# A change to a kernel

A Trainium2 kernel in raw Bass. Each change is traced through the code before it is run; then its result is given, and at the end why.

## The inputs

The reference program's inputs, by name, type and shape:

~~~text
x: float32 [6250, 256]
src: int32 [100000]
dst: int32 [100000]
edge_attr_16: float32 [100000, 16]
edge_attr_4: float32 [100000, 4]
L0_gnn_W_n: float32 [256, 256]
L0_gnn_attn_l: float32 [8, 32, 4]
L0_gnn_attn_r: float32 [8, 32, 4]
L0_gnn_attn_m: float32 [8, 16, 4]
L1_gnn_pW0: float32 [256, 256]
L1_gnn_pb0: float32 [256]
L1_gnn_lW0: float32 [256, 256]
L1_gnn_lb0: float32 [256]
L1_gnn_rW0: float32 [256, 256]
L1_gnn_pW1: float32 [256, 256]
L1_gnn_pb1: float32 [256]
L1_gnn_lW1: float32 [256, 256]
L1_gnn_lb1: float32 [256]
L1_gnn_rW1: float32 [256, 256]
L1_gnn_pW2: float32 [256, 256]
L1_gnn_pb2: float32 [256]
L1_gnn_lW2: float32 [256, 256]
L1_gnn_lb2: float32 [256]
L1_gnn_rW2: float32 [256, 256]
L1_gnn_ln_w: float32 [256]
L1_gnn_ln_b: float32 [256]
~~~

## The kernel

This version passes the check below. Parts that the changes do not touch are left out, as marked.

~~~python
import numpy as np
import concourse.bass as bass
from concourse import mybir
from contextlib import ExitStack
from itertools import count
fp32 = mybir.dt.float32
int32 = mybir.dt.int32
uint8 = mybir.dt.uint8
ALU = mybir.AluOpType
ACT = mybir.ActivationFunctionType
AX = mybir.AxisListType
P = 128
N, E, D = 6250, 100000, 256
HEADS, HD, KINDS, FEATS = 8, 32, 4, 16
LAYERS = 3
BLOCKS = -(-N // P)
# ... lines 17 to 65 left out
ZEROS = 476
ZERO_STORES = 14
# ... lines 68 to 91 left out
class Count:
    def __init__(self, sem, buffers):
        self.sem, self.buffers = sem, buffers
    def done(self, n):
        return self.buffers + n + 1
    def free(self, n):
        return n + 1
# ... lines 99 to 104 left out
        sem = nc.alloc_semaphore(f"{name}_{key}")
# ... lines 106 to 120 left out
def prepare(nc, m, a):
    stack, block, s = phase(nc, "prepare", zeroed=0, iota=0, dv=0, weights=None, left_in=None, right_in=None, edge_weights=None, indices=None, others=None, pairs=None,
                            x0=None, x1=None, x2=None, x3=None, x4=None, x5=None, x6=None, put0=None, put1=None,
                            tr_w=0, wt_done=0, fold=0, folded=0, stats=0, mv=0, sqrt=0, rstd=0, shift=0, h=0, trans=0, ht=0,
                            mm=0, evac=0, sides=0, blank=0, conv=0, flag=0, flag_far=0, odd=0,
# ... lines 126 to 136 left out
    with stack:
        @block.gpsimd
        def _(pool):
# ... lines 140 to 143 left out
            pool.wait_ge(s["zeroed"].sem, 1)
# ... lines 145 to 199 left out
        def _(sp):
            def load(out, in_):
                sp.dma_start(out, in_).then_inc(s["others"], 16)
            def load_rows(g):
                rows = x_g[g:g + 1].rearrange("o p j d -> (o p) j d")
                sp.dma_start(m.root[:, g * GROUP:(g + 1) * GROUP, :], rows).then_inc(s[f"x{g}"], 16)
            def load_layer(l):
                for half, w in ((0, f"L1_gnn_pW{l}"), (1, f"L1_gnn_rW{l}")):
                    load(m.w_pr[:, l, :, half * D:(half + 1) * D], a[w].rearrange("(k p) n -> p k n", p=P))
                for half, w in ((0, f"L1_gnn_pb{l}"), (1, f"L1_gnn_lb{l}")):
                    load(m.bias[:, l, half * D:(half + 1) * D], a[w][None, :].to_broadcast([P, D]))
                load(m.w_l[:, l], a[f"L1_gnn_lW{l}"].rearrange("(k p) n -> p k n", p=P))
            def store(g, first, end):
                at = g * GROUP
                sp.wait_ge(s["evac"].sem, s["evac"].done(at + end - 1))
# ... lines 215 to 234 left out
        def _(act):
            act.wait_ge(s["zeroed"].sem, 1)
# ... lines 237 to 239 left out
            def root_of(g):
# ... lines 241 to 243 left out
                nc.scalar.activation(m.std[:, g, :], m.mv[:, g, :, 1], ACT.Sqrt, bias=m.eps_ln[:, 0:1]).then_inc(s["sqrt"].sem, 1)
            def normed(n):
# ... lines 246 to 248 left out
                nc.scalar.activation(m.root[:, n, :], m.root[:, n, :], ACT.Relu,
                                     bias=m.shift[:, g, j:j + 1], scale=m.rstd[:, g, j:j + 1]).then_inc(s["h"].sem, 1)
            def turned(q):
# ... lines 252 to 254 left out
                nc.scalar.activation(m.node_hT[:, q % 3, 0:pair_cols(q)], m.ps[:, q % 3, 0:pair_cols(q)],
                                     ACT.Copy).then_inc(s["ht"].sem, 1)
            def sides(n):
                act.wait_ge(s["evac"].sem, s["evac"].done(n))
                rows_free(act, n)
                nc.scalar.activation(m.node_rows[:, n // GROUP % 2, n % GROUP, WIDE:ROW + 32], product(n)[:, D:D + 64],
                                     ACT.Copy).then_inc(s["sides"].sem, 1)
# ... lines 262 to 275 left out
        def _(dve):
            def statistics(n):
# ... lines 278 to 280 left out
                nc.vector.bn_stats(m.node_bn[:, g, j, :], m.root[:, n, :]).then_inc(s["stats"].sem, 1)
# ... lines 282 to 291 left out
            def evacuate(n):
# ... lines 293 to 296 left out
                nc.vector.tensor_copy(m.node_rows[:, n // GROUP % 2, n % GROUP, 0:WIDE].rearrange("p (h c) -> p h c", c=HW)[:, :, 0:HD],
                                      product(n)[:, 0:D].rearrange("p (h c) -> p h c", c=HD)).then_inc(s["evac"].sem, 1)
# ... lines 299 to 371 left out
            nc.vector.memset(m.attn_diag[:], 0.0).then_inc(s["zeroed"].sem, 1)
# ... lines 373 to 418 left out
        def _(pe):
            def turn(q):
                if q >= 3:
                    pe.wait_ge(s["ht"].sem, s["ht"].done(q - 3))
                for n in range(2 * q, min(2 * q + 2, BLOCKS)):
                    pe.wait_ge(s["h"].sem, s["h"].done(n))
                    for k in range(2):
                        at = (n % 2 * 2 + k) * P
                        last = nc.tensor.transpose(m.ps[:, q % 3, at:at + P], m.root[:, n, k * P:(k + 1) * P], m.ident[:])
                last.then_inc(s["trans"].sem, 1)
            def multiply(n):
                q, at = divmod(n, 2)
                pe.wait_ge(s["ht"].sem, s["ht"].done(q))
# ... lines 432 to 483 left out
    counted, before = s["counted"].sem, 5 * r - 2 if r else 0
# ... lines 485 to 511 left out
NODE_SEMS = dict(htrans=1, ht=1, proj=1, evac=1, relu=0, put=None, put_free=1)
# ... lines 513 to 530 left out
        last = nc.tensor.transpose(m.ps[:, bank, k * P:(k + 1) * P], rows[:, k * P:(k + 1) * P], m.ident[:])
    return last
def project_transposed(nc, act, m, s, n):
    act.wait_ge(s["htrans"].sem, s["htrans"].done(n))
    act.wait_ge(s["proj"].sem, s["proj"].free(n))
    nc.scalar.activation(m.b_hT[:], m.ps[:, 4, 0:D], ACT.Copy).then_inc(s["ht"].sem, 1)
def project_relu(nc, act, m, s, n):
    act.wait_ge(s["evac"].sem, s["evac"].done(n))
    nc.scalar.activation(m.b_msg[:], m.b_msg[:], ACT.Relu).then_inc(s["relu"].sem, 1)
def project_transpose(nc, pe, m, s, n):
    pe.wait_ge(s["h"].sem, s["h"].done(n))
    pe.wait_ge(s["ht"].sem, s["ht"].free(n))
    transpose_block(nc, m, 4, m.b_h).then_inc(s["htrans"].sem, 1)
def project_multiply(nc, pe, m, s, l, n):
    pe.wait_ge(s["ht"].sem, s["ht"].done(n))
    pe.wait_ge(s["evac"].sem, s["evac"].free(n))
    for k in range(2):
        last = nc.tensor.matmul(m.ps[:, 5, :], m.b_hT[:, k * P:(k + 1) * P], m.w_pr[:, l, k, :], start=(k == 0), stop=(k == 1))
    last.then_inc(s["proj"].sem, 1)
def project_bias(nc, dve, m, s, l, n):
    dve.wait_ge(s["proj"].sem, s["proj"].done(n))
    dve.wait_ge(s["put_free"].sem, s["put_free"].free(n))
    nc.vector.tensor_tensor(m.b_msg[:], m.ps[:, 5, 0:D], m.bias[:, l, 0:D], ALU.add)
    nc.vector.tensor_tensor(of_block(m.root, n), m.ps[:, 5, D:2 * D], m.bias[:, l, D:2 * D], ALU.add).then_inc(s["evac"].sem, 1)
def project_store(sp, m, s, table, n):
    sp.wait_ge(s["relu"].sem, s["relu"].done(n))
    sp.dma_start(block_rows(table, n), m.b_msg[:]).then_inc(s["put"], 16)
# ... lines 558 to 569 left out
def norm_sqrt(nc, act, m, s, n):
    act.wait_ge(s["mv"].sem, s["mv"].done(n))
    nc.scalar.activation(m.b_std[:], m.b_mv[:, 1:2], ACT.Sqrt, bias=m.eps_ln[:, 0:1]).then_inc(s["std"].sem, 1)
def norm_apply(nc, act, m, s, rows, func, n):
    act.wait_ge(s["shift"].sem, s["shift"].done(n))
    act.wait_ge(s["h_free"].sem, s["h_free"].free(n))
    nc.scalar.activation(m.b_h[:], rows, func, bias=m.b_shift[:, 0:1], scale=m.b_rstd[:, 0:1]).then_inc(s["h"].sem, 1)
# ... lines 577 to 590 left out
        last = nc.vector.scalar_tensor_tensor(y, cube, 1.5, y, ALU.add, ALU.mult)
        last.then_inc(newton if i + 2 < NEWTON else s["inv_norm"].sem, 1)
class AttentionNodes:
    sems = dict(NODE_SEMS, **NORM_SEMS, sums=None, floors=0, recips=0, norm=1, x1=1, x1_put=None, x1_free=1, h=1)
    @staticmethod
    def sync(nc, sp, m, a, s):
        def first(n):
            pass
        def second(n):
            if there(n + 1):
                sp.wait_ge(s["x1"].sem, s["x1"].free(n + 1))
                sp.dma_start(m.b_sums[:, 0:SUMC], block_rows(m.sums, n + 1)).then_inc(s["sums"], 16)
                sp.dma_start(m.b_x[:], block_rows(a["x"], n + 1)).then_inc(s["sums"], 16)
            if there(n):
                sp.wait_ge(s["x1"].sem, s["x1"].done(n))
                sp.dma_start(block_rows(m.x1, n), m.b_o[:]).then_inc(s["x1_put"], 16)
# ... lines 607 to 624 left out
    def vector(nc, dve, m, s):
# ... lines 626 to 628 left out
        def second(n):
# ... lines 630 to 638 left out
            nc.vector.reciprocal(m.inv_deg[:, bass.ds(n, 1)], m.b_degree[:])
            nc.vector.reciprocal(m.b_weight[:], m.b_weight[:]).then_inc(s["recips"].sem, 1)
            dve.wait_ge(s["recips"].sem, s["recips"].done(n))
            dve.wait_ge(s["x1_free"].sem, s["x1_free"].free(n))
            dve.wait_ge(s["h"].sem, s["h"].free(n))
            nc.vector.tensor_tensor(m.b_o[:].rearrange("p (h c) -> p h c", c=HD), heads[:, :, 0:HD],
                                    m.b_weight[:, :, None].to_broadcast([P, HEADS, HD]), ALU.mult).then_inc(s["norm"].sem, 1)
            dve.wait_ge(s["norm"].sem, s["norm"].done(n))
            nc.vector.tensor_tensor(m.b_o[:], m.b_o[:], m.b_x[:], ALU.add).then_inc(s["x1"].sem, 1)
            hold(dve, s["x1"].sem, s["x1"].done(n))
            norm_statistics(nc, dve, m, s, m.b_o[:], n)
        return first, second
    @staticmethod
    def scalar(nc, act, m, s):
        def first(n):
            if there(n - 1):
                norm_apply(nc, act, m, dict(s, h_free=s["htrans"]), m.b_o[:], ACT.Relu, n - 1)
# ... lines 656 to 663 left out
class LayerNodes:
# ... lines 665 to 671 left out
    def sync(self, nc, sp, m, a, s):
# ... lines 673 to 681 left out
        def second(n):
            if there(n + 1):
                sp.wait_ge(s["atrans"].sem, s["atrans"].free(n + 1))
# ... lines 685 to 689 left out
    def tensor(self, nc, pe, m, s):
        def first(n):
            if not self.final and there(n - 1):
                project_transpose(nc, pe, m, s, n - 1)
            if there(n):
                pe.wait_ge(s["agg"], 16 * n + 16)
                pe.wait_ge(s["at"].sem, s["at"].free(n))
                transpose_block(nc, m, 0, m.b_sums).then_inc(s["atrans"].sem, 1)
        def second(n):
            if there(n):
                pe.wait_ge(s["at"].sem, s["at"].done(n))
                pe.wait_ge(s["o"].sem, s["o"].free(n))
# ... lines 702 to 708 left out
    def vector(self, nc, dve, m, s):
# ... lines 710 to 712 left out
        def second(n):
            if there(n):
                dve.wait_ge(s["lmm"].sem, s["lmm"].done(n))
                nc.vector.scalar_tensor_tensor(m.b_o[:], m.ps[:, 2, 0:D], m.inv_deg[:, bass.ds(n, 1)], of_block(m.root, n),
# ... lines 717 to 723 left out
            if self.final:
                dve.wait_ge(s["inv_norm"].sem, s["inv_norm"].done(n))
                nc.vector.tensor_scalar(m.b_ey[:], m.b_o[:], m.b_inv_norm[:, 0:1], None, ALU.mult).then_inc(s["y"].sem, 1)
# ... lines 727 to 737 left out
    def scalar(self, nc, act, m, s):
        def first(n):
# ... lines 740 to 743 left out
            if there(n):
                act.wait_ge(s["atrans"].sem, s["atrans"].done(n))
                act.wait_ge(s["lmm"].sem, s["lmm"].free(n))
                nc.scalar.activation(m.b_aT[:], m.ps[:, 0, 0:D], ACT.Copy).then_inc(s["at"].sem, 1)
        def second(n):
            if there(n):
                act.wait_ge(s["o"].sem, s["o"].done(n))
                nc.scalar.activation(m.b_ey[:], m.b_o[:], ACT.Square, accum_out=m.b_norm2[:, 0:1]).then_inc(s["norm2"].sem, 1)
                if not self.final:
                    act.wait_ge(s["inv_norm"].sem, s["inv_norm"].done(n))
                    act.wait_ge(s["htrans"].sem, s["htrans"].free(n))
                    nc.scalar.activation(m.b_h[:], m.b_o[:], ACT.Silu, scale=m.b_inv_norm[:, 0:1]).then_inc(s["h"].sem, 1)
# ... lines 756 to 760 left out
    stack, block, s = phase(nc, name, **nodes.sems)
# ... lines 762 to 807 left out
class Sweep:
    def __init__(self, l):
        self.l, self.final = l, l == LAYERS - 1
        self.chunk0 = l * WORK
        self.slot0 = l * BLOCKS
        self.step0 = l * STEPS
        self.pass0 = l * PASSES
    def block(self, i):
        return ORDER[i]
# ... lines 817 to 825 left out
        for q in range(WORK):
            chunk(q)
        for i in range(BLOCKS - 1, BLOCKS + 2):
            first(i)
            second(i)
def quad_tiles(v):
    q, r = divmod(v % (WORK * DEPTH), DEPTH)
    return chunk_tiles(q)[r::DEPTH]
def lanes_of(q):
    return -(-len(chunk_tiles(q)) // DEPTH)
def landed(v):
    return 16 * sum(len(quad_tiles(x)) for x in range(v % QUADS, v + 1, QUADS))
def ring_pieces(at, cols):
    pieces = []
    while cols > 0:
        some = min(cols, TURNED - at % TURNED)
        pieces.append((at % TURNED, some))
        at, cols = at + some, cols - some
    return pieces
def pair_runs(x):
    first, second = 2 * x % STEPS % BLOCKS, (2 * x + 1) % STEPS % BLOCKS
    return [(0, first, 2)] if second else [(0, first, 1), (1, second, 1)]
def pair_landed(x):
    return 16 * sum(len(pair_runs(y)) for y in range(x % HELD_PAIRS, x + 1, HELD_PAIRS))
def layers(nc, m, a):
    stack, block, s = phase(nc, "layers", rows0=None, rows1=None, rows2=None, rows3=None, rows4=None, rows5=None, rows6=None,
                            rows7=None, rows8=None, rows9=None, placed=0,
                            consts=0, places=None, onehot=0, summed=2, kept=2, flipped=2, merged=1,
                            small0=None, small1=None, pair0=None, pair1=None, pair2=None, pair3=None,
                            cast=0, streamed=0, turned=1,
# ... lines 856 to 862 stand in the diff
        if l:
            for parity in range(2):
                eng.wait_ge(s[f"put{parity}"], 16 * ((BLOCKS * l + 1 - parity) // 2))
    def message_free(eng, u):
        if u >= 2:
            eng.wait_ge(s[f"put{u % 2}"], 16 * (u // 2))
    with stack:
        @block.gpsimd
        def _(pool):
            for w in sweeps:
                table_done(pool, w.l)
                for v in range(w.chunk0 * DEPTH, (w.chunk0 + WORK) * DEPTH):
                    k = v % QUADS
                    if v >= QUADS:
                        pool.wait_ge(s["summed"].sem, s["summed"].done((v - QUADS) // DEPTH))
                    for j, t in enumerate(quad_tiles(v)):
                        pool.indirect_dma_start(m.quad_ring[:, k, j, :], None, m.tables[w.l],
                                                bass.IndirectOffsetOnAxis(ap=m.src[:, t:t + 1], axis=0)).then_inc(s[f"rows{k}"], 16)
        @block.sync
        def _(sp):
            def bunch(g):
                if g >= LAYERS * STEPS // BUNCH:
                    return
                if g >= BUNCHES:
                    sp.wait_ge(s["cast"].sem, s["cast"].done((g - BUNCHES + 1) * BUNCH - 1))
                d = g * BUNCH % STEPS
                j, part = d % BLOCKS, d // BLOCKS
                sp.dma_start(m.a_small[:, g % BUNCHES, :, 0:PASS_COLS[part]],
                             m.adj[j * P:(j + BUNCH) * P, PASS_AT[part]:PASS_AT[part] + PASS_COLS[part]].rearrange("(j p) d -> p j d", p=P)
                             ).then_inc(s[f"small{g % BUNCHES}"], 16)
# ... lines 893 to 903 left out
            def x1_in(w, i):
# ... lines 905 to 908 left out
                else:
                    sp.wait_ge(s["htrans"].sem, s["htrans"].done(w.slot0 - 1))
                sp.dma_start(final_x[i % 2], block_rows(m.x1, w.block(i))).then_inc(s[f"kept{i % 2}"], 16)
            def second(w, i):
                if w.final:
                    if w.there(i - 1):
                        sp.wait_ge(s["out"].sem, s["out"].done(i - 1))
                        sp.dma_start(block_rows(a["out"], w.block(i - 1)), m.l_msg[:, (i - 1) % 2, :]).then_inc(s[f"saved{(i - 1) % 2}"], 16)
                    x1_in(w, i + 1)
                elif w.there(i - 2):
                    u = w.slot0 + i - 2
                    sp.wait_ge(s["relu"].sem, s["relu"].done(u))
                    sp.dma_start(block_rows(m.tables[w.l + 1], w.block(i - 2)), m.l_msg[:, u % 2, :]).then_inc(s[f"put{u % 2}"], 16)
# ... lines 922 to 942 left out
        def _(pe):
            def sweep_step(w, d):
# ... lines 945 to 948 left out
                if j == 0:
                    pe.wait_ge(s["turned"].sem, s["turned"].free(w.pass0 + d // BLOCKS))
                for half in range(2):
                    last = nc.tensor.matmul(m.ps[:, 2 + half, 0:cols], m.m_rows[:, u % HELD_ROWS, half * P:(half + 1) * P], m.a_rows[:, k, 0:cols],
                                            start=(j == 0), stop=(j == BLOCKS - 1))
                last.then_inc(s["streamed"].sem, 1)
            def flip(w, q):
                u, rows = w.chunk0 + q, lanes_of(q) * LANE
                pe.wait_ge(s["kept"].sem, s["kept"].done(u))
                pe.wait_ge(s["placed"].sem, s["placed"].done(u))
                pe.wait_ge(s["merged"].sem, s["merged"].free(u))
                for k in range(2):
                    last = nc.tensor.matmul(m.ps[:, 1, k * VIEW:(k + 1) * VIEW], m.kept_sums[0:rows, u % 2, k * P:(k + 1) * P],
                                            m.lane_put[0:rows, u % 2, :], start=True, stop=True)
                last.then_inc(s["flipped"].sem, 1)
            def turn(w, i):
                if w.final or not w.there(i):
                    return
                u = w.slot0 + i
                pe.wait_ge(s["h"].sem, s["h"].done(u))
                pe.wait_ge(s["ht"].sem, s["ht"].free(u))
                transpose_block(nc, m, 4, m.b_h).then_inc(s["htrans"].sem, 1)
            def combine(w, i, q=None):
                if not w.there(i):
                    return
                n = w.block(i)
                if w.dense(i):
                    pe.wait_ge(s["turned"].sem, s["turned"].done(w.pass0 + part_of(n * P)))
                    at = n * P - PASS_AT[part_of(n * P)]
                    sides = [m.agg_t[:, k, at:at + P] for k in range(2)]
# ... lines 979 to 986 stand in the diff
            def project(w, i):
                if w.final or not w.there(i):
                    return
                u = w.slot0 + i
# ... lines 991 to 997 stand in the diff
                combine(w, i)
                project(w, i - 1)
            for w in sweeps:
                done = 0
                while done < DENSE_EARLY:
                    sweep_step(w, done)
                    done += 1
                def chunk(q):
                    u, i = w.chunk0 + q, w.slot_at(q)
                    def sums(r):
                        v = u * DEPTH + r
                        pe.wait_ge(s[f"rows{v % QUADS}"], landed(v))
                        for j in range(len(quad_tiles(v))):
                            final = r == DEPTH - 1 or j >= len(quad_tiles(v + 1))
                            last = nc.tensor.matmul(m.ps[j * LANE:(j + 1) * LANE, 6 + u % 2, 0:D], m.lane_hot[:, u % 2, j * DEPTH + r, :],
                                                    m.quad_ring[:, v % QUADS, j, :], start=(r == 0), stop=final)
                        if r == DEPTH - 1:
                            last.then_inc(s["summed"].sem, 1)
                    def dense(end):
                        nonlocal done
                        while done < end:
                            sweep_step(w, done)
                            done += 1
                    def node():
                        if i is not None:
                            turn(w, i - 1)
                            dense((done + steps_done(q) + 1) // 2)
                            combine(w, i, q)
                        dense(steps_done(q))
# ... lines 1027 to 1032 left out
                    pe.wait_ge(s["kept"].sem, s["kept"].free(u))
# ... lines 1034 to 1045 left out
        def _(dve):
            def compare(w, q):
                u, tiles = w.chunk0 + q, chunk_tiles(q)
                dve.wait_ge(s["summed"].sem, s["summed"].free(u))
                at = tiles[0] - FIRST_TILE
                nc.vector.tensor_tensor(m.lane_hot[:, u % 2, 0:len(tiles), :], m.iota_row[:, None, 0:LANE].to_broadcast([P, len(tiles), LANE]),
                                        m.dst_at[:, at:at + len(tiles)][:, :, None].to_broadcast([P, len(tiles), LANE]),
                                        ALU.is_equal).then_inc(s["onehot"].sem, 1)
            def put_at(w, q):
                u = w.chunk0 + q
                if u >= 2:
                    dve.wait_ge(s["flipped"].sem, s["flipped"].done(u - 2))
                nc.vector.tensor_scalar(m.lane_put[:, u % 2, :], m.iota_row[:], m.lane_at[:, q:q + 1], None,
                                        ALU.is_equal).then_inc(s["placed"].sem, 1)
            def merge(w, q):
                u, base = w.chunk0 + q, window_base(q)
                again = 2 * MARGIN if q else 0
                fresh = min(window_cols(q), BLOCKS * P - base) - again
                sides = m.ps[:, 1, 0:2 * VIEW].rearrange("p (k n) -> p k n", k=2)
                dve.wait_ge(s["flipped"].sem, s["flipped"].done(u))
                if u:
                    dve.wait_ge(s["merged"].sem, s["merged"].done(u - 1))
                leaving = (base + again + fresh - 1) // P - TURNED // P
                if leaving >= DENSE_BLOCKS:
                    dve.wait_ge(s["lmm"].sem, s["lmm"].done(w.slot0 + ORDER.index(leaving)))
                elif w.l:
                    dve.wait_ge(s["lmm"].sem, s["lmm"].done(w.slot0 - 1))
                done = 0
                for start, cols, add in [(*x, True) for x in ring_pieces(base, again)] + [(*x, False) for x in ring_pieces(base + again, fresh)]:
                    here, new = m.turned_sums[:, :, start:start + cols], sides[:, :, done:done + cols]
                    last = nc.vector.tensor_tensor(here, here, new, ALU.add) if add else nc.vector.tensor_copy(here, new)
                    done += cols
# ... lines 1078 to 1095 stand in the diff
                    return
                dve.wait_ge(s["norm2"].sem, s["norm2"].done(u))
                nc.vector.tensor_scalar(m.b_norm2[:], m.b_norm2[:], NORM_EPS * NORM_EPS, None, ALU.max).then_inc(s["floor"].sem, 1)
                dve.wait_ge(s["floor"].sem, s["floor"].done(u))
                inverse_sqrt(nc, dve, m, s, u)
            def finish(w, i):
                u, x, y = w.slot0 + i, final_x[i % 2], m.l_msg[:, i % 2, :]
                mean, var = m.b_mv[:, 0:1], m.b_mv[:, 1:2]
                dve.wait_ge(s["o"].sem, s["o"].done(u))
                norm_statistics(nc, dve, m, s, m.b_o[:], i)
                dve.wait_ge(s["mv"].sem, s["mv"].done(i))
                nc.vector.scalar_tensor_tensor(m.b_degree[:], mean, mean, var, ALU.mult, ALU.add).then_inc(s["square"].sem, 1)
                dve.wait_ge(s["square"].sem, s["square"].done(i))
                nc.vector.tensor_scalar(m.b_degree[:], m.b_degree[:], float(D), NORM_EPS * NORM_EPS, ALU.mult, ALU.max).then_inc(s["length"].sem, 1)
                dve.wait_ge(s["length"].sem, s["length"].done(i))
                nc.vector.scalar_tensor_tensor(m.b_norm2[:], m.b_degree[:], LN_EPS, var, ALU.mult, ALU.add).then_inc(s["floor"].sem, 1)
                dve.wait_ge(s["floor"].sem, s["floor"].done(u))
                inverse_sqrt(nc, dve, m, s, u)
                dve.wait_ge(s["inv_norm"].sem, s["inv_norm"].done(u))
                nc.vector.scalar_tensor_tensor(m.b_shift[:], mean, -1.0, m.b_inv_norm[:], ALU.mult, ALU.mult).then_inc(s["shift"].sem, 1)
                dve.wait_ge(s[f"kept{i % 2}"], 16 * (i // 2 + 1))
                nc.vector.tensor_tensor(x, x, m.ln_b[:], ALU.add).then_inc(s["biased"].sem, 1)
                dve.wait_ge(s["h"].sem, s["h"].done(u))
                nc.vector.tensor_tensor(y, y, m.ln_w[:], ALU.mult).then_inc(s["scaled"].sem, 1)
                dve.wait_ge(s["scaled"].sem, s["scaled"].done(i))
                dve.wait_ge(s["biased"].sem, s["biased"].done(i))
                nc.vector.tensor_tensor(y, y, x, ALU.add).then_inc(s["out"].sem, 1)
            dve.wait_ge(s["places"], 16)
            for w in sweeps:
                compare(w, 0)
                put_at(w, 0)
                def chunk(q):
                    i = w.slot_at(q)
                    if q + 1 < WORK:
                        compare(w, q + 1)
                    if q:
                        merge(w, q - 1)
                    if q + 1 < WORK:
                        put_at(w, q + 1)
                    if i is not None:
                        first(w, i)
                        second(w, i)
                def late(i):
                    if i == BLOCKS - 1:
                        merge(w, WORK - 1)
                    first(w, i)
                w.walk(chunk, late, lambda i: second(w, i))
        @block.scalar
        def _(act):
            def keep(w, q):
                u = w.chunk0 + q
                act.wait_ge(s["summed"].sem, s["summed"].done(u))
                act.wait_ge(s["flipped"].sem, s["flipped"].free(u))
                rows = lanes_of(q) * LANE
                nc.scalar.activation(m.kept_sums[0:rows, u % 2, :], m.ps[0:rows, 6 + u % 2, 0:D], ACT.Copy).then_inc(s["kept"].sem, 1)
            def first(w, i):
                if w.final:
                    return
# ... lines 1154 to 1161 stand in the diff
                    nc.scalar.activation(m.l_msg[:, u % 2, :], m.l_msg[:, u % 2, :], ACT.Relu).then_inc(s["relu"].sem, 1)
            def second(w, i):
                if not w.there(i):
                    return
                u = w.slot0 + i
                if not w.final:
                    act.wait_ge(s["o"].sem, s["o"].done(u))
                    nc.scalar.activation(m.b_ey[:], m.b_o[:], ACT.Square, accum_out=m.b_norm2[:, 0:1]).then_inc(s["norm2"].sem, 1)
                    act.wait_ge(s["inv_norm"].sem, s["inv_norm"].done(u))
                    act.wait_ge(s["htrans"].sem, s["htrans"].free(u))
                    nc.scalar.activation(m.b_h[:], m.b_o[:], ACT.Silu, scale=m.b_inv_norm[:, 0:1]).then_inc(s["h"].sem, 1)
                    return
                act.wait_ge(s["shift"].sem, s["shift"].done(i))
                if i >= 2:
                    act.wait_ge(s[f"saved{i % 2}"], 16 * (i // 2))
                else:
                    for parity in range(2):
                        act.wait_ge(s[f"put{parity}"], 16 * ((w.slot0 + 1 - parity) // 2))
                nc.scalar.activation(m.l_msg[:, i % 2, :], m.b_o[:], ACT.Identity, bias=m.b_shift[:, 0:1],
                                     scale=m.b_inv_norm[:, 0:1]).then_inc(s["h"].sem, 1)
            def turn(w, part):
                act.wait_ge(s["streamed"].sem, s["streamed"].done(w.step0 + (part + 1) * BLOCKS - 1))
                used = w.slot0 + (ORDER.index(PASS_AT[part] // P - 1) if part else ORDER.index(DENSE_BLOCKS - 1) - BLOCKS)
                if used >= 0:
                    act.wait_ge(s["lmm"].sem, s["lmm"].done(used))
                cols = PASS_COLS[part]
                for k in range(2):
                    last = nc.scalar.activation(m.agg_t[:, k, 0:cols], m.ps[:, 2 + k, 0:cols], ACT.Copy)
                last.then_inc(s["turned"].sem, 1)
            def cast(u):
# ... lines 1192 to 1196 left out
                nc.scalar.activation(m.a_rows[:, u % STREAM, 0:cols], m.a_small[:, g % BUNCHES, j, 0:cols], ACT.Copy).then_inc(s["cast"].sem, 1)
# ... lines 1198 to 1217 left out
def attention(nc, m, a):
    stack, block, s = phase(nc, "attend", rows0=None, rows1=None, rows2=None, rows3=None, rows4=None, rows5=None, rows6=None,
# ... lines 1220 to 1224 left out
                            h=0, x1_put=None, htrans=0, ht=0, proj=0, evac=0, relu=0, put=None,
                            keys=None, zeros=0, zeroed=None, counted=0, built=None)
# ... lines 1227 to 1249 left out
    with stack:
        @block.gpsimd
        def _(pool):
            placed = 0
            for c in range(CHUNKS):
# ... lines 1255 to 1257 left out
                if c >= BUILD_FROM:
                    if not placed:
                        pool.wait_ge(s["counted"].sem, COUNTED + 2)
                        pool.wait_ge(s["zeroed"], 16 * ZERO_STORES)
# ... lines 1262 to 1267 left out
        def _(sp):
# ... lines 1269 to 1298 left out
            def x1_out(n):
                sp.wait_ge(s["x1"].sem, s["x1"].done(n))
                sp.dma_start(block_rows(m.x1, n), m.b_o[:]).then_inc(s["x1_put"], 16)
            def message_out(n):
                sp.wait_ge(s["relu"].sem, s["relu"].done(n))
                sp.dma_start(block_rows(m.tables[0], n), m.b_msg[:]).then_inc(s["put"], 16)
# ... lines 1305 to 1314 left out
            for c in range(steps):
# ... lines 1316 to 1321 left out
                if ZERO_FROM <= c < ZERO_FROM + ZERO_STORES:
                    if c == ZERO_FROM:
                        sp.wait_ge(s["zeros"].sem, 1)
                    pieces = BLOCKS * DENSE // (4 * ZEROS * ZERO_STORES)
                    first = (c - ZERO_FROM) * pieces * 4 * ZEROS
                    sp.dma_start(m.adj.rearrange("(p r) d -> p (r d)", p=P)[:, first:first + pieces * 4 * ZEROS].rearrange("p (k n) -> p k n", k=pieces),
                                 m.zero_rows[:, None, :].to_broadcast([P, pieces, 4 * ZEROS])).then_inc(s["zeroed"], 16)
# ... lines 1329 to 1340 left out
        def _(pe):
# ... lines 1342 to 1373 left out
                pe.wait_ge(s["bwd"].sem, s["bwd"].done(c))
                nc.tensor.transpose(m.ps[:, 1, 512 - cols:512], m.seg_max, m.ident[0:cols, 0:cols]).then_inc(s["mt"].sem, 1)
            def sum_tiles(c, tiles):
                parity, k = c % 2, c % RING
                if tiles[0] == 0:
                    pe.wait_ge(s["denoms"].sem, s["denoms"].done(c))
                    pe.wait_ge(s["weighed"].sem, s["weighed"].done(c))
                    pe.wait_ge(s["onehot"].sem, s["onehot"].done(c))
                    pe.wait_ge(s["kept"].sem, s["kept"].free(c))
                for t in tiles:
                    last = nc.tensor.matmul(m.ps[:, 6 + parity, 0:SUMC], m.one_hot[:, parity, t, :], m.ring[:, k, t, 0:SUMC],
                                            start=(t == 0), stop=(c == 0 and t == TILES - 1))
                if tiles[-1] < TILES - 1:
                    return
                if c:
                    pe.wait_ge(s["kept"].sem, s["kept"].done(c - 1))
                    pe.wait_ge(s["shifted"].sem, s["shifted"].done(c - 1))
                    last = nc.tensor.matmul(m.ps[:, 6 + parity, 0:SUMC], m.shift_mat[:, parity, :], m.sums_out[:, 1 - parity, :],
                                            start=False, stop=True)
                last.then_inc(s["summed"].sem, 1)
            def sum_tile(c, t):
                if 0 <= c < CHUNKS:
                    sum_tiles(c, range(t, t + 1))
            def turn(n):
                pe.wait_ge(s["h"].sem, s["h"].done(n))
                if n:
                    pe.wait_ge(s["ht"].sem, s["ht"].done(n - 1))
                transpose_block(nc, m, 4, m.b_h).then_inc(s["htrans"].sem, 1)
            def project(n):
                pe.wait_ge(s["ht"].sem, s["ht"].done(n))
# ... lines 1404 to 1410 stand in the diff
                if 0 <= c - 2 < CHUNKS:
                    sum_tiles(c - 2, range(HELD, TILES))
                if 0 <= c + 3 < CHUNKS:
                    kinds_of(c + 3)
                kind_tiles(c + 3, range(0, 4))
                if 0 <= c + 1 < CHUNKS:
                    to_heads(c + 1)
                if 0 <= c < CHUNKS:
                    to_edges(c)
                sum_tile(c - 1, 0)
                kind_tiles(c + 3, range(4, 5))
                sum_tile(c - 1, 1)
                kind_tiles(c + 3, range(5, 6))
                sum_tile(c - 1, 2)
                kind_tiles(c + 3, range(6, TILES))
                if 0 <= c + 3 < CHUNKS:
                    left_of(c + 3)
                sum_tile(c - 1, 3)
                sum_tile(c - 1, 4)
                for n in at_step(c, 3):
                    project(n)
                for n in at_step(c, 2):
                    turn(n)
        @block.vector
        def _(dve):
            def score_of(c):
                k = c % EDGES
                at, cols = score_at(c), TILES * HEADS
                kinds4 = m.ps[:, 0, 0:TILES * 32].rearrange("p (t h n) -> p t h n", t=TILES, n=KINDS)
                prod4 = m.kinds.rearrange("p (t h n) -> p t h n", t=TILES, n=KINDS)
# ... lines 1441 to 1483 left out
                                        weights[:, :, :, None].to_broadcast([P, TILES, HEADS, HD]),
                                        ALU.mult).then_inc(s["weighed"].sem, 1)
            def node(n):
                dve.wait_ge(s["sums"], 32 * n + 32)
                heads = m.b_sums[:, 0:WIDE].rearrange("p (h c) -> p h c", c=HW)
                nc.vector.tensor_scalar(m.b_degree[:], m.b_sums[:, WIDE:SUMC], 1.0, None, ALU.max)
                nc.vector.tensor_scalar(m.b_weight[:], heads[:, :, HD], 1.0e-30, None, ALU.max).then_inc(s["floors"].sem, 1)
                dve.wait_ge(s["floors"].sem, s["floors"].done(n))
                nc.vector.reciprocal(m.inv_deg[:, n:n + 1], m.b_degree[:])
                nc.vector.reciprocal(m.b_weight[:], m.b_weight[:]).then_inc(s["recips"].sem, 1)
                dve.wait_ge(s["recips"].sem, s["recips"].done(n))
                if n:
                    dve.wait_ge(s["x1_put"], 16 * n)
                    dve.wait_ge(s["h"].sem, s["h"].done(n - 1))
                nc.vector.tensor_tensor(m.b_o[:].rearrange("p (h c) -> p h c", c=HD), heads[:, :, 0:HD],
                                        m.b_weight[:, :, None].to_broadcast([P, HEADS, HD]), ALU.mult).then_inc(s["norm"].sem, 1)
                dve.wait_ge(s["norm"].sem, s["norm"].done(n))
                nc.vector.tensor_tensor(m.b_o[:], m.b_o[:], m.b_x[:], ALU.add).then_inc(s["x1"].sem, 1)
            def node_norm(n):
                dve.wait_ge(s["x1"].sem, s["x1"].done(n))
                norm_statistics(nc, dve, m, s, m.b_o[:], n)
                dve.wait_ge(s["mv"].sem, s["mv"].done(n))
                nc.vector.tensor_scalar(m.b_norm2[:], m.b_mv[:, 1:2], LN_EPS, None, ALU.add).then_inc(s["var"].sem, 1)
                dve.wait_ge(s["var"].sem, s["var"].done(n))
                inverse_sqrt(nc, dve, m, s, n)
                dve.wait_ge(s["inv_norm"].sem, s["inv_norm"].done(n))
                nc.vector.scalar_tensor_tensor(m.b_shift[:], m.b_mv[:, 0:1], -1.0, m.b_inv_norm[:],
                                               ALU.mult, ALU.mult).then_inc(s["shift"].sem, 1)
            def biased(n):
# ... lines 1513 to 1520 stand in the diff
            dve.wait_ge(s["consts"].sem, 1)
            for c in range(-4, steps):
                if 0 <= c - 1 < CHUNKS:
                    below_max(c - 1)
                if 0 <= c + 2 < CHUNKS:
                    score_of(c + 2)
                if 0 <= c < CHUNKS:
                    run_maxima(c)
                if 0 <= c - 1 < CHUNKS:
                    weigh(c - 1)
                if c >= COUNT_FROM:
                    piece = c - COUNT_FROM
                    if piece < 3 * RUN_PARTS:
                        count_piece(nc, dve, m, s, piece)
                    elif piece == 3 * RUN_PARTS:
                        place_cells(nc, dve, m, s)
                for n in at_step(c, 1):
                    node_norm(n)
# ... lines 1539 to 1546 stand in the diff
        @block.scalar
        def _(act):
            def soften(c):
                act.wait_ge(s["diff"].sem, s["diff"].done(c))
                if c >= 2:
                    act.wait_ge(s["weighed"].sem, s["weighed"].done(c - 2))
                nc.scalar.activation(m.weights[:, c % 2], m.diff, ACT.Exp, scale=1.0 / 3.0).then_inc(s["expd"].sem, 1)
                nc.scalar.activation(ring_heads[c % RING][:, :, :, HD], m.diff.rearrange("p (t h) -> p t h", h=HEADS), ACT.Exp,
                                     scale=1.0 / 3.0).then_inc(s["denoms"].sem, 1)
            def other_side(c):
                act.wait_ge(s[f"ends{c % ENDS}"], 16 * (c // ENDS + 1))
                if c:
                    act.wait_ge(s["right"].sem, s["right"].done(c - 1))
                nc.scalar.activation(m.one_hotT, m.dst_bc[:, c % ENDS, :], ACT.Abs, bias=m.window_p[:, c:c + 1],
                                     scale=-1.0).then_inc(s["distance"].sem, 1)
                act.wait_ge(s["distance"].sem, s["distance"].done(c))
                nc.scalar.activation(m.one_hotT, m.one_hotT, ACT.Relu, bias=1.0, scale=-1.0).then_inc(s["oht"].sem, 1)
            def own_side(c):
                if c >= 2:
                    act.wait_ge(s["summed"].sem, s["summed"].done(c - 2))
                for t in range(TILES):
                    at = c * TILES + t
                    last = nc.scalar.activation(m.one_hot[:, c % 2, t, :], m.iota_row[:, 0:P], ACT.Abs,
                                                bias=m.dst_rel[:, at:at + 1], scale=-1.0)
                last.then_inc(s["apart"].sem, 1)
                act.wait_ge(s["apart"].sem, s["apart"].done(c))
                nc.scalar.activation(m.one_hot[:, c % 2], m.one_hot[:, c % 2], ACT.Relu, bias=1.0, scale=-1.0).then_inc(s["onehot"].sem, 1)
            def keep(c):
                act.wait_ge(s["summed"].sem, s["summed"].done(c))
                if c >= 2:
                    act.wait_ge(s[f"store{c % 2}"], 16 * (c // 2))
                nc.scalar.activation(m.sums_out[:, c % 2, :], m.ps[:, 6 + c % 2, 0:SUMC], ACT.Copy).then_inc(s["kept"].sem, 1)
            def normed(n):
                act.wait_ge(s["shift"].sem, s["shift"].done(n))
                if n:
                    act.wait_ge(s["htrans"].sem, s["htrans"].done(n - 1))
                nc.scalar.activation(m.b_h[:], m.b_o[:], ACT.Relu, bias=m.b_shift[:, 0:1],
# ... lines 1584 to 1592 stand in the diff
            for c in range(-4, steps):
                if 0 <= c - 1 < CHUNKS:
                    soften(c - 1)
                if 0 <= c - 2 < CHUNKS:
                    keep(c - 2)
                for n in at_step(c, 3):
                    turned(n)
                if 0 <= c < CHUNKS:
                    own_side(c)
                if 0 <= c + 4 < CHUNKS:
                    other_side(c + 4)
                for n in at_step(c, 1):
                    normed(n)
                for n in at_step(c, 4):
                    positive(n)
def any_tile(nc, m, a, name, cols, table, into, attend):
    stack, block, s = phase(nc, name, edges=None, edges_free=1, index=0, got=None, scores=0, sT=0, sTc=0, rowmax=0,
                            same=0, first=0, uniq=0, work=0, ready=0, put=None, summed=0, merged=0, expd=0)
    weigh = attend == "sum"
    tiles = CHUNKS * TILES
    with stack:
        @block.sync
        def _(sp):
            with sp.Fori(0, tiles) as t:
                sp.wait_ge(s["edges_free"].sem, s["edges_free"].free(t))
                sp.dma_start(m.g_dst_bc, m.dst_tiles[bass.ds(t, 1)].to_broadcast([P, P])).then_inc(s["edges"], 16)
                sp.dma_start(m.g_featT, a["feat_tiles"][bass.ds(t, 1)].rearrange("o f e -> (o f) e")).then_inc(s["edges"], 16)
                sp.dma_start(m.g_mask, a["mask_tiles"][bass.ds(t, 1)].rearrange("o p n -> (o p) n")).then_inc(s["edges"], 16)
        @block.gpsimd
        def _(pool):
# ... lines 1623 to 1725 left out
    stack, block, s = phase(nc, "dests", loaded=None)
# ... lines 1727 to 1732 left out
    stack, block, s = phase(nc, "fill", filled=0, stored=None)
# ... lines 1734 to 1743 left out
def build(nc, a):
# ... lines 1745 to 1760 left out
    with ExitStack() as ctx:
# ... lines 1762 to 1775 left out
        m.w_pr = sb("w_pr", [P, LAYERS, 2, 2 * D])
        m.w_l = sb("w_l", [P, LAYERS, 2, D])
        m.bias = sb("bias", [P, LAYERS, 2 * D])
# ... lines 1779 to 1788 left out
        m.inv_deg = sb("inv_deg", [P, BLOCKS])
        m.root = sb("root", [P, BLOCKS, D])
# ... lines 1791 to 1795 left out
        root = m.root[:].rearrange("p b c -> p (b c)")
# ... lines 1797 to 1801 left out
        m.same = part(root, RUN_PART * SWEEP)
        m.later, m.earlier, m.some = part(root, OWN), part(root, OWN), part(root, OWN)
        m.zero_floats = root[:, BLOCKS * D - ZEROS:]
        m.zero_rows = m.zero_floats.bitcast(uint8)
        assert at[0] <= BLOCKS * D - ZEROS
# ... lines 1807 to 1812 left out
        m.b_o = sb("block_o", [P, D])
        m.b_h = sb("block_h", [P, D])
        m.b_hT = sb("block_hT", [P, D])
        m.b_aT = sb("block_aT", [P, D])
        m.b_ey = sb("block_ey", [P, D])
        m.b_msg = sb("block_msg", [P, D])
# ... lines 1819 to 1893 left out
        m.l_msg = part(work, 2 * D).rearrange("p (k n) -> p k n", k=2)
# ... lines 1895 to 1902 left out
        m.g_scores = root[:, 0:CHUNKS * TILES * HEADS].rearrange("p (t h) -> p t h", h=HEADS)
# ... lines 1904 to 1914 left out
        m.ps = ctx.enter_context(nc.psum_tensor("ps", [P, 8, 512], fp32))
# ... lines 1916 to 1979 left out
~~~

## The check

Each version is built for the chip and then run in the instruction-level simulator with its race detector on. The run must end, and the outputs must be finite and agree with the reference within bounds. A version can fail by a data race, a semaphore race, a deadlock, NaN or inf, wrong values, a read of memory that it has not written, or a refusal by the build. The simulator fills memory that was never written with NaN and refuses most reads of bytes that still belong to an earlier tile.

## Change 1, to the kernel above

~~~diff
--- before.py
+++ after.py
@@ -856,7 +856,7 @@
                             lmm=1, o=1, norm2=0, floor=0, newton=0, inv_norm=0, h=1,
                             htrans=1, ht=1, proj=1, evac=1, relu=0, put0=None, put1=None,
                             stats=0, mv=0, square=0, length=0, shift=0, kept0=None, kept1=None, biased=0, scaled=0, out=1,
-                            saved0=None, saved1=None)
+                            rooted=0, saved0=None, saved1=None)
     sweeps = [Sweep(l) for l in range(LAYERS)]
     final_x = [m.b_x[:], m.b_h[:]]
     def table_done(eng, l):
@@ -979,8 +979,11 @@
                 else:
                     at = n * P % TURNED
                     sides = [m.turned_sums[:, k, at:at + P] for k in range(2)]
+                pe.wait_ge(s["o"].sem, s["o"].free(w.slot0 + i))
+                for k in range(2):
+                    nc.tensor.matmul(m.ps[:, 0, D:2 * D], m.root[:, n, k * P:(k + 1) * P], m.w_pr[:, w.l, k, D:2 * D],
+                                     start=(k == 0), stop=(k == 1))
                 pe.wait_ge(s["merged"].sem, s["merged"].done(w.chunk0 + (q - 1 if q is not None else WORK - 1)))
-                pe.wait_ge(s["o"].sem, s["o"].free(w.slot0 + i))
                 for k in range(2):
                     last = nc.tensor.matmul(m.ps[:, 0, 0:D], sides[k], m.w_l[:, w.l, k, :], start=(k == 0), stop=(k == 1))
                 last.then_inc(s["lmm"].sem, 1)
@@ -991,7 +994,7 @@
                 pe.wait_ge(s["ht"].sem, s["ht"].done(u))
                 pe.wait_ge(s["evac"].sem, s["evac"].free(u))
                 for k in range(2):
-                    last = nc.tensor.matmul(m.ps[:, 5, :], m.b_hT[:, k * P:(k + 1) * P], m.w_pr[:, w.l + 1, k, :],
+                    last = nc.tensor.matmul(m.ps[:, 5, 0:D], m.root[:, w.block(i), k * P:(k + 1) * P], m.w_pr[:, w.l + 1, k, 0:D],
                                             start=(k == 0), stop=(k == 1))
                 last.then_inc(s["proj"].sem, 1)
             def second(w, i):
@@ -1078,18 +1081,19 @@
                 last.then_inc(s["merged"].sem, 1)
             def first(w, i):
                 if not w.final and w.there(i - 2):
-                    u, n = w.slot0 + i - 2, w.block(i - 2)
+                    u = w.slot0 + i - 2
                     dve.wait_ge(s["proj"].sem, s["proj"].done(u))
                     message_free(dve, u)
-                    nc.vector.tensor_tensor(m.l_msg[:, u % 2, :], m.ps[:, 5, 0:D], m.bias[:, w.l + 1, 0:D], ALU.add)
-                    nc.vector.tensor_tensor(m.root[:, n, :], m.ps[:, 5, D:2 * D], m.bias[:, w.l + 1, D:2 * D],
+                    nc.vector.tensor_tensor(m.l_msg[:, u % 2, :], m.ps[:, 5, 0:D], m.bias[:, w.l + 1, 0:D],
                                             ALU.add).then_inc(s["evac"].sem, 1)
             def second(w, i):
                 if not w.there(i):
                     return
                 u, n = w.slot0 + i, w.block(i)
                 dve.wait_ge(s["lmm"].sem, s["lmm"].done(u))
-                nc.vector.scalar_tensor_tensor(m.b_o[:], m.ps[:, 0, 0:D], m.inv_deg[:, n:n + 1], m.root[:, n, :],
+                nc.vector.tensor_tensor(m.b_o[:], m.ps[:, 0, D:2 * D], m.bias[:, w.l, D:2 * D], ALU.add).then_inc(s["rooted"].sem, 1)
+                dve.wait_ge(s["rooted"].sem, s["rooted"].done(u))
+                nc.vector.scalar_tensor_tensor(m.b_o[:], m.ps[:, 0, 0:D], m.inv_deg[:, n:n + 1], m.b_o[:],
                                                ALU.mult, ALU.add).then_inc(s["o"].sem, 1)
                 if w.final:
                     finish(w, i)
@@ -1154,8 +1158,7 @@
                 if w.there(i - 1):
                     u = w.slot0 + i - 1
                     act.wait_ge(s["htrans"].sem, s["htrans"].done(u))
-                    act.wait_ge(s["proj"].sem, s["proj"].free(u))
-                    nc.scalar.activation(m.b_hT[:], m.ps[:, 4, 0:D], ACT.Copy).then_inc(s["ht"].sem, 1)
+                    nc.scalar.activation(m.root[:, w.block(i - 1), :], m.ps[:, 4, 0:D], ACT.Copy).then_inc(s["ht"].sem, 1)
                 if w.there(i - 2):
                     u = w.slot0 + i - 2
                     act.wait_ge(s["evac"].sem, s["evac"].done(u))
@@ -1404,7 +1407,7 @@
                 if n:
                     pe.wait_ge(s["evac"].sem, s["evac"].done(n - 1))
                 for k in range(2):
-                    last = nc.tensor.matmul(m.ps[:, 5, :], m.b_hT[:, k * P:(k + 1) * P], m.w_pr[:, 0, k, :],
+                    last = nc.tensor.matmul(m.ps[:, 5, 0:D], m.root[:, n, k * P:(k + 1) * P], m.w_pr[:, 0, k, 0:D],
                                             start=(k == 0), stop=(k == 1))
                 last.then_inc(s["proj"].sem, 1)
             for c in range(-4, steps):
@@ -1513,8 +1516,7 @@
                 dve.wait_ge(s["proj"].sem, s["proj"].done(n))
                 if n:
                     dve.wait_ge(s["put"], 16 * n)
-                nc.vector.tensor_tensor(m.b_msg[:], m.ps[:, 5, 0:D], m.bias[:, 0, 0:D], ALU.add)
-                nc.vector.tensor_tensor(m.root[:, n, :], m.ps[:, 5, D:2 * D], m.bias[:, 0, D:2 * D], ALU.add).then_inc(s["evac"].sem, 1)
+                nc.vector.tensor_tensor(m.b_msg[:], m.ps[:, 5, 0:D], m.bias[:, 0, 0:D], ALU.add).then_inc(s["evac"].sem, 1)
             nc.vector.memset(m.score, 0.0)
             nc.vector.memset(m.zero_floats, 0.0).then_inc(s["zeros"].sem, 1)
             nc.vector.tensor_copy(m.step_att, m.step[:]).then_inc(s["consts"].sem, 1)
@@ -1539,8 +1541,6 @@
                 for n in at_step(c, 0):
                     node(n)
                 for n in at_step(c, 4):
-                    if n == BLOCKS - -(-ZEROS // D):
-                        dve.wait_ge(s["zeroed"], 16 * ZERO_STORES)
                     biased(n)
                 if 0 < c < CHUNKS:
                     shifting(c)
@@ -1584,9 +1584,9 @@
                                      scale=m.b_inv_norm[:, 0:1]).then_inc(s["h"].sem, 1)
             def turned(n):
                 act.wait_ge(s["htrans"].sem, s["htrans"].done(n))
-                if n:
-                    act.wait_ge(s["proj"].sem, s["proj"].done(n - 1))
-                nc.scalar.activation(m.b_hT[:], m.ps[:, 4, 0:D], ACT.Copy).then_inc(s["ht"].sem, 1)
+                if n == BLOCKS - -(-ZEROS // D):
+                    act.wait_ge(s["zeroed"], 16 * ZERO_STORES)
+                nc.scalar.activation(m.root[:, n, :], m.ps[:, 4, 0:D], ACT.Copy).then_inc(s["ht"].sem, 1)
             def positive(n):
                 act.wait_ge(s["evac"].sem, s["evac"].done(n))
                 nc.scalar.activation(m.b_msg[:], m.b_msg[:], ACT.Relu).then_inc(s["relu"].sem, 1)
~~~

### Trace

1. Hunks, in order.
 - 856: adds semaphore `rooted=0` to the layers phase.
 - 979: `combine` gains two matmuls into `m.ps[:, 0, D:2 * D]` from `m.root[:, n, ...]` and `m.w_pr[:, w.l, k, D:2 * D]`; the `o` wait moves above the `merged` wait.
 - 991: `project` reads `m.root` instead of `m.b_hT` and fills only `m.ps[:, 5, 0:D]`.
 - 1078: DVE `first` no longer writes `m.root`; `second` builds `m.b_o` in two instructions.
 - 1154: ACT writes the turned h into `m.root[:, w.block(i - 1), :]`; the `proj` wait goes.
 - 1404, 1513, 1539, 1584: the same in attention; the `zeroed` wait moves from DVE to ACT.

2. Count values. `rooted=0` gives `done(u)` = u+1. `second(w, i)` runs once per slot with u = l*49 + i, so u = 0 waits for 1, u = 70 for 71, and u = 146 for 147, each after its own increment. DVE is the only incrementer and waits each time. The printed layers names come to between fifty and sixty, far below 256.

3. Meaning of the algebra. Before, the root term for layer l was h times `w_pr[:, l, :, D:2D]` plus `bias[:, l, D:2D]`, made at the end of the previous layer (attention for l = 0, `w.l + 1` in the sweep). Now `combine` uses `w.l` and DVE adds `m.bias[:, w.l, D:2 * D]`. Layer 0 uses index 0 and layer 2 uses 2, so the indices agree. `transpose_block` puts half k at columns k*P, `m.ps[:, 4, 0:D]` is copied whole, and `m.root[:, n, k * P:(k + 1) * P]` picks the same half as `b_hT` did. The sum and its shapes stay the same.

4. PSUM bank 0. Does the second group's `start` destroy the first? Both groups occupy one 2 KiB bank: columns 256..511, then 0..255. The Trainium skill's PSUM page says a `first_mm` clears the written bits of the whole bank but not data, and the harm arises when a group is still open. The root group has ended with k = 1 before `sides[0]` starts, and nothing accumulates into D:2D afterwards. The data survive.

5. Bank 0 between PE and DVE. DVE reads both halves after `lmm.done(u)`, whose increment sits on the last matmul; the TensorE page has matmuls complete in program order, so the root group is complete too. For u+1 PE now waits `o.free(u+1)` = u+2 before the root matmuls, and `o.done(u)` = 1+u+1 = u+2. The `o` increment is on the second DVE read, which itself waited on `rooted`. Had the wait stayed below, the first new matmul would have collided; its move closes that. No other printed layers access uses bank 0: flip has 1, streaming 2 and 3, turning 4, project 5, sums 6 and 7.

6. DVE operands. `tensor_tensor` takes PSUM plus SBUF bias; `scalar_tensor_tensor` takes PSUM, a [P, 1] SBUF scalar, and SBUF `b_o`. Each has one PSUM tensor. The read of `b_o` after its write follows `dve.wait_ge(s["rooted"].sem, s["rooted"].done(u))`, which the same-engine rule needs.

7. Is the earlier overwrite of `b_o` safe against ACT's Silu of u-1? The first write still stands behind `lmm.done(u)`. In `node()`, PE runs `turn(w, i - 1)`, with its `h.done(u-1)`, before `combine(w, i, q)`. In the last sweep `finish` itself waits `h.done(u)`. For slots run through the late route the turn call is in lines left out, but the old write stood behind the same wait at the same place.

8. `m.root` in the sweep. ACT overwrites block(i-1) with the next layer's h after `htrans.done(u)`. PE issued that transpose after `h.done(u)`, which followed `o.done(u)`, which followed `lmm(u)`, hence after the root matmuls that read the old contents. Slot 0: combine 0, o 0, h 0, transpose 0, overwrite. Slot 48 follows the same chain. The project read follows `ht.done(u)`.

9. Next sweep's first read. `combine(w+1, 0)` has no `ht` wait. Did PE meet one earlier? `project(w, i - 1)` waits `ht.done` for slots through 48, since the walk runs to `BLOCKS + 1`; PE therefore observed every write before the next sweep. Layer 0 reads what attention wrote, and PE's `project(n)` there waited `ht.done(n)`; the phase has ended too.

10. Removed `proj` wait on ACT. It protected `b_hT`, which the printed fast path no longer writes. Bank 4 is still guarded by PE's `ht.free(u)`, and in attention by `ht.done(n - 1)`. Bank 5 is guarded by `evac`, now attached to the sole DVE read. `m.l_msg` is still preceded by `message_free`, and `b_msg` by `put`.

11. Attention: ACT now writes a buffer that also holds scratch. `m.same`, `m.later`, `m.earlier` and `m.some` are parts of root, used by counting on DVE. Formerly DVE wrote root too, at `at_step(c, 4)`, behind `proj.done(n)`. Can `turned(n)` on ACT overtake counting? It waits htrans, which needs h, then `shift.done(n)`, issued by DVE in `node_norm(n)` at `at_step(c, 1)`. In one iteration `count_piece` and `place_cells` precede `node_norm`. All counting up to block n's stage 1 is thereby ordered; only later counting could be exposed. `COUNT_FROM`, `RUN_PARTS`, `at_step` and the start of the parts are left out, so this neither fails nor fully closes on the page.

12. Zero source. `BLOCKS - -(-ZEROS // D)` = 49 - 2 = 47; block 47 begins at float 12032, and zero floats at 12544 - 476 = 12068. ACT waits 16 * 14 = 224 before writing block 47, and block 48 follows on the same queue. Block 46 ends at 12032, clear of it. The stores wait only on `zeros` among printed lines, so the moved wait shows no cycle.

13. Pool and fallback. No printed wait held DVE's old root writes for Pool, so a Pool read there would have been unordered before as well. `LayerNodes` reads root untransposed, and `project_bias` writes it so; whether the build ever joins `attention` to `LayerNodes` is in lines left out.

14. Padding rows of block 48: 6250 - 6144 = 106 rows are real. The turned padding is columns of the stationary operand and affects only padding output rows, as with `b_hT`. Nothing new is unwritten: each root block is written in full before `project` reads it.

15. Weighing. No certain fault appears. The riskiest new access is ACT's write in `turned(n)` over DVE scratch, ordered by `act.wait_ge(s["htrans"].sem, s["htrans"].done(n))` back to `node_norm`; a remaining race would need counting to last past block 0's stage 1. In the sweep the bank-0 access is closed by the moved `o` wait. The forecast is a pass, with a data race as the likeliest alternative.

Verdict before the run: it passes the check (chance of passing: 80 in 100).

### Result

The version passed the check. It also gave the right result on a Trainium2 chip.

## Why change 1 passed

A near version failed with a data race:

~~~text
PsumBankConflict: PSUM bank conflict (core 0): DVE READ(ps) and the earlier PE WRITE(ps) both use PSUM bank 0, partitions 0-31, and nothing orders them: the earlier instruction is PE instruction #2847 and engine DVE is only synchronized with PE instructions through #2845.
Prior Instruction I-27290 :  PE Matmult out=[dt.float32@ps_set:[[4096, 128], [1, 256]]] in=[dt.float32@w_l_set+256:[[1536, 128], [1, 256]], dt.float32@attention_work_set+4512:[[5966, 128], [1, 128]]] start_tensor_calc=False stop_tensor_calc=True tile_size=(128, 128) tile_position=(0, 0)  update:S[layers2_lmm]++1
[cut]
~~~

From that version to this one:

~~~diff
--- before.py
+++ after.py
@@ -857,5 +857,5 @@
                             htrans=1, ht=1, proj=1, evac=1, relu=0, put0=None, put1=None,
                             stats=0, mv=0, square=0, length=0, shift=0, kept0=None, kept1=None, biased=0, scaled=0, out=1,
-                            own=0, rooted=0, saved0=None, saved1=None)
+                            rooted=0, saved0=None, saved1=None)
     sweeps = [Sweep(l) for l in range(LAYERS)]
     final_x = [m.b_x[:], m.b_h[:]]
@@ -982,7 +982,6 @@
                 pe.wait_ge(s["o"].sem, s["o"].free(w.slot0 + i))
                 for k in range(2):
-                    last = nc.tensor.matmul(m.ps[:, 0, D:2 * D], m.root[:, n, k * P:(k + 1) * P], m.w_pr[:, w.l, k, D:2 * D],
-                                            start=(k == 0), stop=(k == 1))
-                last.then_inc(s["own"].sem, 1)
+                    nc.tensor.matmul(m.ps[:, 0, D:2 * D], m.root[:, n, k * P:(k + 1) * P], m.w_pr[:, w.l, k, D:2 * D],
+                                     start=(k == 0), stop=(k == 1))
                 pe.wait_ge(s["merged"].sem, s["merged"].done(w.chunk0 + (q - 1 if q is not None else WORK - 1)))
                 for k in range(2):
@@ -1092,7 +1091,6 @@
                     return
                 u, n = w.slot0 + i, w.block(i)
-                dve.wait_ge(s["own"].sem, s["own"].done(u))
+                dve.wait_ge(s["lmm"].sem, s["lmm"].done(u))
                 nc.vector.tensor_tensor(m.b_o[:], m.ps[:, 0, D:2 * D], m.bias[:, w.l, D:2 * D], ALU.add).then_inc(s["rooted"].sem, 1)
-                dve.wait_ge(s["lmm"].sem, s["lmm"].done(u))
                 dve.wait_ge(s["rooted"].sem, s["rooted"].done(u))
                 nc.vector.scalar_tensor_tensor(m.b_o[:], m.ps[:, 0, 0:D], m.inv_deg[:, n:n + 1], m.b_o[:],
~~~

The most fragile place is PSUM bank 0, which now holds both products of a slot: the root term in `m.ps[:, 0, D:2 * D]` and the aggregate in `m.ps[:, 0, 0:D]`. The root group finishes first, so DVE could read its half while PE still writes the other.

The near version did so. It put an `own` increment on the root group and let the `rooted` addition wait only for that. Its message names a PE Matmult into 256 columns from the start of `ps`, updating `layers2_lmm`: the last aggregate matmul, #2847, while DVE was synchronized only through #2845. The DVE instruction is not printed; likely it is the `rooted` addition, and #2845 likely the matmul that carried `own`.

Here `dve.wait_ge(s["lmm"].sem, s["lmm"].done(u))` stands before that addition. The increment sits on the last matmul of both groups, and the skill has matmuls complete in program order. For the next slot, `pe.wait_ge(s["o"].sem, s["o"].free(w.slot0 + i))` precedes the new matmuls and asks for the same u+2 that `o.done(u)` means.

The rule is in the message and on the skill's PSUM page: bank and quadrant count, not columns. The page's written-bit rule also lets the second `start` leave the finished root data in place.

The trace in hindsight. The forecast was right. Step 5 decided it: both DVE reads follow `lmm`, and PE's next root matmuls follow `o`.

Step 5 is false in "the first new matmul would have collided". On the chunk route of the first two sweeps, PE's `turn(w, i - 1)` already waits for `h`, which ACT increments only after `o`, so the slot before is read. In the last sweep `turn` returns at once, so the moved wait is likely needed there, unless a wait in the lines left out already orders it (not run).

Steps 7, 11 and 13 rested partly on lines left out. The passing run settles its own schedule for them: no race was reported on the reused `m.root` scratch, and the check found no fault in any mix of root layouts it ran.

To carry over. When a second matmul group is put into the same PSUM bank and quadrants, check that the reader of the first group's columns waits for the last matmul into the whole bank, or that the second group waits for that reader, and that the next slot's first matmul waits for the last read.
